# A change to a kernel

A Trainium2 kernel in raw Bass for eight cores. Each change is traced through the code before it is run; then its result is given, and at the end why.

## The inputs

From the reference program:

~~~python
kernel_name = 'mk_recurrent_d1_jaxref_1024_68e8c8'
def setup_inputs(seed: int = 0):
    np.random.seed(seed)
    _w = jnp.asarray
    def _L0_attn_setup():
        import jax, jax.numpy as jnp
        import numpy as np
        BASE = 10000.0
        NUM_HEADS = 16
        HEAD_DIM = 64
        def make_R(num_tokens, head_dim, base):
            pos = jnp.arange(num_tokens)
            rel = (pos[None, :] - pos[:, None]).astype(jnp.float32)
            pos_idx = jnp.arange(0, head_dim, 2).astype(jnp.float32)
            div_term = base ** (-pos_idx / head_dim)
            div2 = jnp.repeat(div_term, 2)
            angle_rates = rel[..., None] * div2
            even = jnp.arange(head_dim) % 2 == 0
            return jnp.where(even, jnp.sin(angle_rates), jnp.cos(angle_rates))
        key = jax.random.key(seed)
        ks = jax.random.split(key, 8)
        b, s, d_in, d_out = (4, 1024, 1024, 1024)
        h, hd = (NUM_HEADS, HEAD_DIM)
        scale = 0.02
        return {'x': jax.random.normal(ks[0], (b, s, d_in), jnp.float32), 'Wq': jax.random.normal(ks[1], (d_out, d_in), jnp.float32) * scale, 'Wk': jax.random.normal(ks[2], (d_out, d_in), jnp.float32) * scale, 'Wv': jax.random.normal(ks[3], (d_out, d_in), jnp.float32) * scale, 'Wo': jax.random.normal(ks[4], (d_out, d_out), jnp.float32) * scale, 'bo': jax.random.normal(ks[5], (d_out,), jnp.float32) * scale, 'u': jax.random.normal(ks[6], (h, hd), jnp.float32), 'v': jax.random.normal(ks[7], (h, hd), jnp.float32)}
    _L0_attn_in = _L0_attn_setup()
    def _L0_ffn_setup():
        import jax, jax.numpy as jnp
        import numpy as np
        D_MODEL, D_FF, N_EXPERTS, TOP_K = (1024, 4096, 8, 2)
        key = jax.random.key(seed)
        k0, k1, k2, k3 = jax.random.split(key, 4)
        x = jax.random.normal(k0, (2, 2048, D_MODEL), dtype=jnp.float32)
        Wg = jax.random.normal(k1, (D_MODEL, N_EXPERTS), dtype=jnp.float32) * 0.02
        W1 = jax.random.normal(k2, (N_EXPERTS, D_MODEL, D_FF), dtype=jnp.float32) * 0.02
        b1 = jnp.zeros((N_EXPERTS, D_FF), dtype=jnp.float32)
        W2 = jax.random.normal(k3, (N_EXPERTS, D_FF, D_MODEL), dtype=jnp.float32) * 0.02
        b2 = jnp.zeros((N_EXPERTS, D_MODEL), dtype=jnp.float32)
        return {'x': x, 'Wg': Wg, 'W1': W1, 'b1': b1, 'W2': W2, 'b2': b2}
    _L0_ffn_in = _L0_ffn_setup()
    _d = {
        "L0_attn_x": _L0_attn_in["x"],
        "L0_attn_Wq": _L0_attn_in["Wq"],
        "L0_attn_Wk": _L0_attn_in["Wk"],
        "L0_attn_Wv": _L0_attn_in["Wv"],
        "L0_attn_Wo": _L0_attn_in["Wo"],
        "L0_attn_bo": _L0_attn_in["bo"],
        "L0_attn_u": _L0_attn_in["u"],
        "L0_attn_v": _L0_attn_in["v"],
        "L0_ffn_Wg": _L0_ffn_in["Wg"],
        "L0_ffn_W1": _L0_ffn_in["W1"],
        "L0_ffn_b1": _L0_ffn_in["b1"],
        "L0_ffn_W2": _L0_ffn_in["W2"],
        "L0_ffn_b2": _L0_ffn_in["b2"],
    }
    _x0 = _d["L0_attn_x"]
    _d["L0_attn_x"] = jax.random.normal(jax.random.fold_in(jax.random.key(seed), 1), (16, 2048, 1024), dtype=_x0.dtype)
    del _x0
    return _d
~~~

## The kernel

This version passes the check below. Parts that the changes do not touch are left out, as marked.

~~~python
import contextlib
import numpy as np
import concourse.bass as bass
import concourse.mybir as mybir
from concourse.bass_utils import run_bass_kernel_spmd
F32 = mybir.dt.float32
BF16 = mybir.dt.bfloat16
U32 = mybir.dt.uint32
AF = mybir.ActivationFunctionType
ALU = mybir.AluOpType
AX = mybir.AxisListType
NB = 2
S = 2048
D = 1024
H = 16
HD = 64
HP = H // 2
NE = 8
DF = 4096
T = NB * S
NTT = T // 128
NDT = D // 128
EXP_BIAS = -20.0
NU = NB * HP
UPB = 8
UPU = 64
NUNIT = NU * UPU
FILL = ("K0", "Q0", "S0", "K1", "Q1", "S1", "K2", "Q2", "S2", "K3", "Q3", "S3",
        "V0", "V1", "V2", "V3", "V4", "V5", "V6", "V7")
FILL_END = (16, 32, 42, 50, 66, 76, 84, 100, 110, 118, 134, 140, 144, 152, 160, 168, 176, 184, 192, 200)
NG = len(FILL)
# ... lines 32 to 37 stand in the diff
    names = []
    for name, end in zip(FILL, FILL_END):
        if U == NU - 1 and name[0] == "V":
            continue
        before = (end if U < NU - 1 or name != "S3" else 136) - (1 if name[0] == "V" else 2)
# ... lines 43 to 45 left out
BLK = 256
RT = BLK // 128
NBLK = (2 * T + NE * (BLK - 1)) // BLK
NCH = NBLK * 4
# ... lines 50 to 62 stand in the diff
    x_d = dram("x", (T, D), F32, "ExternalInput")
    wqT_d = dram("wqT", (D, D), F32, "ExternalInput")
    wkT_d = dram("wkT", (D, D), F32, "ExternalInput")
    wvT_d = dram("wvT", (D, D), F32, "ExternalInput")
# ... lines 67 to 69 left out
    ucol_d = dram("ucol", (128, HP), F32, "ExternalInput")
    vcol_d = dram("vcol", (128, HP), F32, "ExternalInput")
    tcc_d = dram("tcc", (128, S), F32, "ExternalInput")
    tsn_d = dram("tsn", (128, S), F32, "ExternalInput")
# ... lines 74 to 80 stand in the diff
    w2_d = dram("w2", (NE, DF, D), F32, "ExternalInput")
    btab_d = dram("btab", (NE * 128, 32 + D), F32, "ExternalInput")
    out_d = dram("out", (T, D), F32, "ExternalOutput")
    wvbf_hbm = dram("wvbf_scr", (D, D), BF16, "Internal")
    w1_hbm = dram("w1_scr", (NE * 4 * 128, 8 * 1024), BF16, "Internal")
# ... lines 86 to 92 stand in the diff
        es.enter_context(nc.allow_low_precision(
            reason="bf16 matmul operands with fp32 accumulation; bf16 staging within measured tolerance"))
        def sem(name):
            return es.enter_context(nc.semaphore(name))
        d_cst_sp = sem("d_cst_sp")
        d_cst_gp = sem("d_cst_gp")
        d_wg = sem("d_wg")
        d_idn = sem("d_idn")
        d_wvbf = sem("d_wvbf")
        d_x = [sem(f"d_x{i}") for i in range(4)]
# ... lines 103 to 111 stand in the diff
        d_w1 = [sem(f"d_w1_{i}") for i in range(4)]
        d_w2 = [sem(f"d_w2_{i}") for i in range(4)]
        d_xsT = [sem("d_xsT0"), sem("d_xsT1")]
# ... lines 115 to 122 left out
        v_self = sem("v_self")
        v_cst = sem("v_cst")
# ... lines 125 to 128 left out
        v_O = sem("v_O")
        v_route = sem("v_route")
        a_self = sem("a_self")
        a_xh = sem("a_xh")
        a_xnf = sem("a_xnf")
# ... lines 134 to 138 left out
        t_gate = sem("t_gate")
        t_rank = sem("t_rank")
        t_grp = sem("t_grp")
        t_score = sem("t_score")
        t_av = sem("t_av")
        a_exp = sem("a_exp")
        v_grp = sem("v_grp")
# ... lines 146 to 151 stand in the diff
        v_y = sem("v_y")
        t_s = sem("t_s")
        a_t1 = sem("a_t1")
# ... lines 155 to 159 left out
        def sb_in(stack):
            def sb(name, shape, dt):
                return stack.enter_context(nc.sbuf_tensor(name, list(shape), dt))
            return sb
        sb = sb_in(es)
        ones1 = sb("ones1", (1, 128), BF16)
        cst = sb("cst", (128, 2), F32)
        w1c = sb("w1c", (128, NTT), F32)
        w2c = sb("w2c", (128, NTT), F32)
        pos1 = sb("pos1", (128, NTT), U32)
# ... lines 170 to 176 stand in the diff
            xnT = sb2("xnT", (128, NDT * T), BF16)
            wqT_b = sb2("wqT_b", (128, NDT * D), BF16)
            wkT_b = sb2("wkT_b", (128, NDT * D), BF16)
            wvq = [sb2(f"wvq{i}", (128, NDT * 256), BF16) for i in range(2)]
# ... lines 181 to 188 stand in the diff
            ident = sb2("ident_s", (128, 128), BF16)
            wg_f = sb2("wg_f", (128, NDT * NE), F32)
            wg_hl = sb2("wg_hl", (128, NDT * 2 * NE), BF16)
            ltri = sb2("ltri_s", (128, 128), BF16)
            ones = sb2("ones_s", (128, 128), BF16)
            rtab = sb2("rtab_s", (128, C_END), F32)
            esP1 = contextlib.ExitStack()
            with esP1:
# ... lines 197 to 205 stand in the diff
                r_lo = sbp("r_lo", (128, NTT * NE), F32)
                r_lg = sbp("r_lg", (128, NTT * NE), F32)
                r_eq = sbp("r_eq", (128, NTT * NE), F32)
                r_o1 = sbp("r_o1", (128, NTT * NE), F32)
                r_o2 = sbp("r_o2", (128, NTT * NE), F32)
                r_lg2 = sbp("r_lg2", (128, NTT * NE), F32)
                r_o = sbp("r_o", (128, (NTT + 1) * NE), BF16)
                r_pos = sbp("r_pos", (128, (NTT + 1) * NE), F32)
                r_m1 = sbp("r_m1", (128, NTT), F32)
                r_m2 = sbp("r_m2", (128, NTT), F32)
# ... lines 216 to 223 left out
                r_es = sbp("r_es", (128, NBLK), F32)
                r_es2 = sbp("r_es2", (128, NBLK), F32)
                r_same = sbp("r_same", (128, NBLK), F32)
                r_esg = sbp("r_esg", (128, NBLK), F32)
            Qbuf = [[sb2(f"Qbuf{u}_{i}", (128, S), BF16) for i in range(2)] for u in range(2)]
            vaug = [sb2(f"vaug{i}", (128, 2 * 16 * 192), BF16) for i in range(2)]
            z_sb = [sb2(f"z_sb{i}", (128, 512), BF16) for i in range(2)]
            t1c = [sb2(f"t1c{i}", (128, 512), BF16) for i in range(2)]
# ... lines 232 to 236 left out
            psA_ = [es2.enter_context(nc.psum_tensor(f"psA_{i}", [128, 512], F32)) for i in range(2)]
            psP_ = [es2.enter_context(nc.psum_tensor(f"psP_{i}", [128, 512], F32)) for i in range(2)]
# ... lines 239 to 241 left out
            psR = psA_[1][:, 0:(NTT + 1) * NE]
        es3 = contextlib.ExitStack()
        with es3:
# ... lines 245 to 254 left out
            psH = [es3.enter_context(nc.psum_tensor(f"psH{i}", [128, 512], F32)) for i in range(NPH)]
            psO = [es3.enter_context(nc.psum_tensor(f"psO{i}", [128, D], F32)) for i in range(RT)]
        es4 = contextlib.ExitStack()
        with es4:
# ... lines 259 to 272 left out
            psS = [es4.enter_context(nc.psum_tensor(f"psS{i}", [128, D], F32)) for i in range(4)]
        N_CST_SP = 6 * 16
        N_CST_GP = 8 * 16
        block = es.enter_context(nc.Block())
        @block.sync
        def _(sp):
            def x_load(g):
                if g >= 4:
                    sp.wait_ge(a_xnf, g - 3)
                sp.dma_start(out=xt[g % 4][:], in_=x_d[g * 128:(g + 1) * 128, :]).then_inc(d_x[g % 4], 16)
# ... lines 283 to 287 left out
            x_load(2)
            x_load(3)
            sp.dma_start(out=ucol[:], in_=ucol_d).then_inc(d_cst_sp, 16)
            sp.dma_start(out=vcol[:], in_=vcol_d).then_inc(d_cst_sp, 16)
# ... lines 292 to 309 stand in the diff
                qi = n % 4
# ... lines 311 to 316 stand in the diff
                    sp.wait_ge(t_f, 32 * (k - 1))
                for r in range(RT):
# ... lines 319 to 334 stand in the diff
                    xs_load(1)
                sp.wait_ge(v_ctx, 8 * (U + 1))
                sp.dma_start(out=ctx_hbm[hp * 128:(hp + 1) * 128, b * S:(b + 1) * S],
# ... lines 338 to 347 left out
            for i in range(2):
                sp.wait_ge(d_ctx[i], 16 * (NU // 2))
# ... lines 350 to 374 left out
        def _(gp):
            for w_sb_, w_d_ in ((wkT_b, wkT_d), (wqT_b, wqT_d)):
                gp.wait_ge(a_xnf, 4)
                gp.dma_start(out=w_sb_.ap().rearrange("p (dt n) -> p dt n", dt=NDT),
                             in_=w_d_.rearrange("(dt p) n -> p dt n", p=128)).then_inc(d_cst_gp, 16)
            gp.dma_start(out=tcc[:], in_=tcc_d).then_inc(d_cst_gp, 16)
            gp.dma_start(out=tsn[:], in_=tsn_d).then_inc(d_cst_gp, 16)
# ... lines 382 to 414 stand in the diff
                if k >= 2:
                    gp.wait_ge(d_xsT[k % 2], 32 * (k // 2))
                for r in range(RT):
                    gp.indirect_dma_start(out=xg[k % 2][:, r * D:(r + 1) * D], out_offset=None, in_=xn_hbm,
                                          in_offset=bass.IndirectOffsetOnAxis(ap=idxt[:, RT * k + r:RT * k + r + 1], axis=0),
                                          ).then_inc(d_xg[k % 2], 16)
            wlim = gp.to_reg(NE * 4 * 128 - 1)
            def w1_gather(c):
                k, fq = c // 4, c % 4
                if fq == 0:
# ... lines 425 to 427 left out
                    gp.indirect_dma_start(out=bt[k % 2][:], out_offset=None, in_=btab_d,
                                          in_offset=bass.IndirectOffsetOnAxis(ap=idxb[:, k:k + 1], axis=0),
# ... lines 430 to 432 left out
                gp.indirect_dma_start(out=W1r[fq][:], out_offset=None, in_=w1_hbm,
                                      in_offset=bass.IndirectOffsetOnAxis(ap=idxw[:, c:c + 1], axis=0),
                                      bounds_check=wlim, oob_is_err=False).then_inc(d_w1[fq], 16)
            def w2_gather(c):
                k, fq = c // 4, c % 4
                if k >= 1:
                    gp.wait_ge(t_s2, RT * (c - 3))
                gp.indirect_dma_start(out=W2r[fq][:], out_offset=None, in_=w2_hbm,
                                      in_offset=bass.IndirectOffsetOnAxis(ap=idxw[:, c:c + 1], axis=0),
# ... lines 442 to 451 stand in the diff
                    gp.wait_ge(t_av, NUNIT)
                w1_gather(c)
                w2_gather(c - 2)
                if c % 4 == 3 and c // 4 + 2 < NBLK:
# ... lines 456 to 460 left out
            gp.wait_ge(v_y, RT * NBLK)
            gp.wait_ge(d_ctx[0], 16 * (NU // 2))
            gp.wait_ge(d_ctx[1], 16 * (NU // 2))
            gp.dma_start(out=woT_b.ap().rearrange("p (dt n) -> p dt n", dt=NDT),
                         in_=woT_d.rearrange("(dt p) n -> p dt n", p=128)).then_inc(d_wo, 16)
            gp.wait_ge(d_ys[0], 16 * ((NBLK + 1) // 2))
            gp.wait_ge(d_ys[1], 16 * (NBLK // 2))
            for i in range(NTT):
# ... lines 469 to 471 left out
                gp.indirect_dma_start(out=y1[i % 3][:], out_offset=None, in_=ys_hbm,
                                      in_offset=bass.IndirectOffsetOnAxis(ap=pos1[:, i:i + 1], axis=0),
                                      ).then_inc(d_y1[i % 3], 16)
                gp.indirect_dma_start(out=y2[i % 3][:], out_offset=None, in_=ys_hbm,
                                      in_offset=bass.IndirectOffsetOnAxis(ap=pos2[:, i:i + 1], axis=0),
                                      ).then_inc(d_y2[i % 3], 16)
        @block.tensor
        def _(pe):
# ... lines 480 to 487 left out
            def hi_transpose(g):
                pe.wait_ge(a_xh, g + 1)
# ... lines 490 to 497 left out
            for g in range(NTT):
# ... lines 499 to 504 left out
                              wg_hl[:, dt * 16:(dt + 1) * 16], start=(dt == 0), stop=False)
                pe.wait_ge(a_lo, g + 1)
                for dt in range(NDT):
# ... lines 508 to 533 stand in the diff
                                   xnT[:, t0:t0 + 512], start=(dt == 0), stop=(dt == NDT - 1))
                    if dt == NDT - 1:
                        mm.then_inc(t_grp, 1)
                    yield 2
                    if kind == "K" and idx > 0 and dt == 3:
# ... lines 539 to 558 stand in the diff
                                       wvq[P % 2][:, dt * 256:(dt + 1) * 256],
                                       start=(dt == 0), stop=(dt == NDT - 1))
# ... lines 561 to 575 stand in the diff
            def scores(n):
                U, r = n // UPU, n % UPU
                ig, hh, jp = r // 16, (r // 8) % 2, r % 8
# ... lines 579 to 585 stand in the diff
                                   Kbuf[U % 2][hh][:, (2 * jp + s) * 128:(2 * jp + s + 1) * 128],
                                   Qbuf[U % 2][hh][:, ig * 512:(ig + 1) * 512], start=True, stop=True)
                mm.then_inc(t_score, 1)
            def attend(n):
# ... lines 590 to 594 left out
                for s in range(2):
                    jt = 2 * jp + s
                    v0 = (U % 2) * 3072 + jt * 192 + 64 * hh
# ... lines 598 to 605 stand in the diff
            scores(1)
            for U in range(NU):
                nxt = fill(U + 1) if U + 1 < NU else None
                spent = 0
                for r in range(UPU):
                    n = U * UPU + r
# ... lines 612 to 617 stand in the diff
            def s1(c):
                k = c // 4
                if c % 4 == 0:
                    pe.wait_ge(d_xsT[k % 2], 16 * RT * (k // 2 + 1))
                pe.wait_ge(d_w1[c % 4], 16 * (k + 1))
                for ft in range(8):
# ... lines 624 to 626 left out
                    for dt in range(NDT):
                        mm = pe.matmul(psH[n % NPH][:, 0:BLK],
# ... lines 629 to 631 left out
                    mm.then_inc(t_f, 1)
            def s2(c):
# ... lines 634 to 636 left out
                if c == 0:
                    pe.wait_ge(v_ctx, 8 * NU)
                if c % 4 == 0 and k > 0:
                    pe.wait_ge(v_y, RT * k)
                for rt in range(RT):
                    for ft in range(8):
                        for half in range(2):
                            mm = pe.matmul(psO[rt][:, half * 512:(half + 1) * 512],
# ... lines 645 to 658 left out
            for i in range(NTT):
# ... lines 660 to 668 left out
                for hp in range(HP):
                    for half in range(2):
                        mm = pe.matmul(psS[i % 4][:, half * 512:(half + 1) * 512],
# ... lines 672 to 676 left out
        def _(act):
            act.wait_ge(v_cst, 1)
            step = 0
            def lo_evac(g):
                act.wait_ge(t_lo, g + 1)
                if g >= 2:
                    act.wait_ge(t_gate, g - 1)
                act.activation(loT[g % 2][:], psL[g % 2], AF.Copy).then_inc(a_lo, 1)
            for g in range(NTT):
                r = rs[g % 2]
                act.wait_ge(v_stat, g + 1)
                if g >= 2:
                    act.wait_ge(a_xnf, g - 1)
                act.activation(r[:, 0:1], mv[g % 3][:, 1:2], AF.Ln, bias=cst[:, 0:1], scale=1.0).then_inc(a_self, 1)
                step += 1
                act.wait_ge(a_self, step)
                act.activation(r[:, 1:2], r[:, 0:1], AF.Exp, bias=0.0, scale=-0.5).then_inc(a_self, 1)
                step += 1
                act.wait_ge(a_self, step)
                act.activation(r[:, 2:3], mv[g % 3][:, 2:3], AF.Copy, scale=r[:, 1:2]).then_inc(a_self, 1)
# ... lines 697 to 699 left out
                if g >= 3:
                    act.wait_ge(d_xn[g % 3], 16 * (g // 3))
                    act.wait_ge(t_hi, g - 2)
                    act.wait_ge(v_xl, g - 2)
                act.activation(xh[g % 3][:], xt[g % 4][:], AF.Identity, bias=r[:, 2:3], scale=r[:, 1:2]).then_inc(a_xh, 1)
                if g >= 2:
                    act.wait_ge(v_xl, g - 1)
                act.activation(xnf[g % 2][:], xt[g % 4][:], AF.Identity, bias=r[:, 2:3],
                               scale=r[:, 1:2]).then_inc(a_xnf, 1)
# ... lines 709 to 716 stand in the diff
                    act.wait_ge(t_av, n - 2)
                act.activation(exp_sb[n % 3][:], psS_[n % 2][:], AF.Exp, bias=cst[:, 1:2]).then_inc(a_exp, 1)
            act.wait_ge(t_av, NUNIT)
            for c in range(NCH):
# ... lines 721 to 725 left out
                for ft in range(8):
# ... lines 727 to 729 left out
                    act.activation(hb[c % 3][:, ft * BLK:(ft + 1) * BLK], psH[n % NPH][:, 0:BLK], AF.Relu,
                                   bias=bt[k % 2][:, f:f + 1]).then_inc(a_h, 1)
            act.wait_ge(v_y, RT * NBLK)
            act.wait_ge(t_s2, RT * NCH)
            act.wait_ge(d_ys[0], 16 * ((NBLK + 1) // 2))
            act.wait_ge(d_ys[1], 16 * (NBLK // 2))
            act.wait_ge(d_ctx[0], 16 * (NU // 2))
            act.wait_ge(d_ctx[1], 16 * (NU // 2))
            for i in range(NTT):
# ... lines 739 to 741 left out
                act.activation(t1[i % 2][:], y1[i % 3][:], AF.Copy, scale=w1c[:, i:i + 1]).then_inc(a_t1, 1)
# ... lines 743 to 746 left out
        @block.vector
        def _(v):
            v.memset(ones1[:], 1.0)
# ... lines 750 to 756 stand in the diff
            def split_wg(step):
                wgf3 = wg_f.ap().rearrange("p (dt e) -> p dt e", e=NE)
                whl3 = wg_hl.ap().rearrange("p (dt e) -> p dt e", e=2 * NE)
# ... lines 760 to 765 left out
            def lo_part(g):
                v.wait_ge(a_xnf, g + 1)
# ... lines 768 to 773 left out
                v.tensor_tensor(xl[g % 2][:], xnf[g % 2][:], xh[g % 3][:], ALU.subtract).then_inc(v_xl, 1)
            for g in range(NTT):
# ... lines 776 to 781 left out
                if g >= 3:
                    v.wait_ge(a_xnf, g - 2)
# ... lines 784 to 864 left out
            v.tensor_tensor(cmps, r_eb.ap().unsqueeze(1).to_broadcast([128, NBLK, NE]),
                            rtab[:, C_SIO:C_IOW].rearrange("p (s e) -> p s e", e=NE), ALU.is_le).then_inc(v_self, 1)
# ... lines 867 to 869 left out
            v.tensor_tensor(e3(r_lg), r_pos[:, 0:NTT * NE].rearrange("p (t e) -> p t e", e=NE),
                            r_base.ap().unsqueeze(1).to_broadcast(SH), ALU.add).then_inc(v_self, 1)
            step += 1
            v.wait_ge(v_self, step)
            v.tensor_scalar(r_es2[:], r_es[:], float(NE - 1), None, ALU.min).then_inc(v_self, 1)
# ... lines 875 to 877 left out
            v.tensor_tensor(r_same[:, 1:NBLK], r_es2[:, 1:NBLK], r_es2[:, 0:NBLK - 1], ALU.is_equal).then_inc(v_self, 1)
# ... lines 879 to 882 left out
            v.tensor_tensor(r_lg2[:], r_o2[:], r_lg[:], ALU.mult).then_inc(v_self, 1)
            step += 1
            v.wait_ge(v_self, step)
            v.reduce_sum(r_m1[:], e3(r_lo), axis=AX.X)
            v.reduce_sum(r_m2[:], e3(r_lg2), axis=AX.X)
# ... lines 888 to 896 stand in the diff
            v.tensor_copy(idxb[:], r_es[:]).then_inc(v_route, 1)
            for i in range(3):
                v.wait_ge(d_xn[i], 16 * ((NTT - 1 - i) // 3 + 1))
            for L in range(2):
                v.memset(vaug[L].ap().rearrange("p (j c) -> p j c", c=192)[:, :, 64:128], 1.0)
            def evac(U, name):
                hp, kind, idx = U % HP, name[0], int(name[1])
                ps = psP_[0] if kind == "K" else psP_[1]
                sl = slice(idx * 512, (idx + 1) * 512)
                Kb, Qb = Kbuf[U % 2], Qbuf[U % 2]
                v.wait_ge(t_grp, pos(U, name))
                if idx == 0 and U >= 2:
                    v.wait_ge(t_score, UPU * (U - 1))
                if kind == "K":
                    v.tensor_copy(Kb[0][0:64, sl], ps[0:64, :])
                    v.tensor_copy(Kb[1][64:128, sl], ps[64:128, :]).then_inc(v_grp, 1)
                elif kind == "Q":
                    v.tensor_scalar(z_sb[idx % 2][:], ps[:], vcol[:, hp:hp + 1], None, ALU.add).then_inc(v_z, 1)
# ... lines 915 to 925 stand in the diff
                va = vaug[P % 2].ap().rearrange("p (u j c) -> p u j c", u=2, j=16)
                ps = psP_[jt % 2][:, 0:256].rearrange("p (u h c) -> p u h c", u=2, h=2)
                v.wait_ge(t_grp, count)
                if jt == 0 and P >= 2:
                    v.wait_ge(t_av, UPU * (2 * P - 2))
                v.tensor_copy(va[:, :, jt, 0:64], ps[:, :, 0, :])
                v.tensor_copy(va[:, :, jt, 128:192], ps[:, :, 1, :]).then_inc(v_grp, 1)
            def drain(U, name):
                if name[0] == "V":
# ... lines 935 to 949 stand in the diff
                        continue
                    B = m // UPB
                    BU, hh, ig = B // 8, B % 2, (B % 8) // 2
                    o, oc = 64 * hh, 64 * (1 - hh)
                    if part == 0:
                        v.wait_ge(t_av, m + 1)
# ... lines 956 to 959 left out
                    else:
# ... lines 961 to 963 left out
                        v.tensor_tensor(ctx_buf[BU % 2][o:o + 64, ig * 512:(ig + 1) * 512],
                                        psA_[B % 2][o:o + 64, :], rec[o:o + 64, :], ALU.mult).then_inc(v_ctx, 1)
            v.wait_ge(a_exp, NUNIT)
            v.wait_ge(t_av, NUNIT)
            for k in range(NBLK):
# ... lines 969 to 971 left out
                for rt in range(RT):
                    v.wait_ge(t_s2, RT * (4 * k + 3) + rt + 1)
                    v.tensor_tensor(ysb[k % 2][:, rt * D:(rt + 1) * D], psO[rt][:], bt[k % 2][:, 32:32 + D],
                                    ALU.add).then_inc(v_y, 1)
# ... lines 976 to 1006 left out
def host_prep(inputs):
# ... lines 1008 to 1018 left out
    consts = {
# ... lines 1020 to 1025 left out
    ucol = np.zeros((128, HP), np.float32)
    vcol = np.zeros((128, HP), np.float32)
# ... lines 1028 to 1039 left out
    consts["tcc"] = f(np.tile(cos_t, (4, 1)))
# ... lines 1041 to 1051 left out
    rtab = np.zeros((128, C_END), np.float32)
    rtab[:, C_KEY:C_THR] = np.tile(8.0 - np.arange(NE), NTT)[None]
    rtab[:, C_THR:C_TRI] = np.tile(BLK * np.arange(KB), NE)[None]
    rtab[:, C_TRI:C_SIO] = np.tril(np.ones((NE, NE))).reshape(1, -1)
# ... lines 1056 to 1064 stand in the diff
def kernel(**inputs):
    import ml_dtypes
    consts, xs = host_prep(inputs)
# ... lines 1068 to 1073 stand in the diff
    res = run_bass_kernel_spmd(nc, in_maps, core_ids=list(range(8)))
    outs = [r["out"].reshape(NB, S, D) for r in res.results]
    return np.concatenate(outs, 0)
~~~

## The check

Each version is built for the chip and then run in the instruction-level simulator with its race detector on. The run must end, and the outputs must be finite and agree with the reference within bounds. A version can fail by a data race, a semaphore race, a deadlock, NaN or inf, wrong values, a read of memory that it has not written, or a refusal by the build. The simulator fills memory that was never written with NaN and refuses most reads of bytes that still belong to an earlier tile.

## Change 1, to the kernel above

~~~diff
--- before.py
+++ after.py
@@ -32,6 +32,10 @@
 FILL_UNITS = 58
 def pos(U, name):
     return 8 + U * NG + FILL.index(name) + 1
+def vpos(U, name):
+    return 4 + (U - 1) * NG + FILL.index(name) + 1
+def apos(name):
+    return 8 + [f for f in FILL if f[0] != "S"].index(name) + 1
 def target(U, r):
     return min(FILL_END[-1] if U < NU - 1 else 136, FILL_END[-1] * (r + 1) // FILL_UNITS)
 def done_in(U, r):
@@ -50,13 +54,17 @@
 NPH = 8 - 2 * RT
 KB = -(-T // BLK)
 XROWS = NBLK * BLK
+NSL = XROWS // 128
+HOT = 128 + 2 * NSL
+WV_AT = 24
 C_KEY = 0
 C_THR = C_KEY + NTT * NE
 C_TRI = C_THR + NE * KB
 C_SIO = C_TRI + NE * NE
 C_IOW = C_SIO + NBLK * NE
 C_IOB = C_IOW + NCH
-C_END = C_IOB + NBLK
+C_TT = C_IOB + NBLK
+C_END = C_TT + NTT
 def build(nc):
     def dram(name, shape, dt, kind):
         return nc.dram_tensor(name, list(shape), dt, kind=kind).ap()
@@ -74,7 +82,7 @@
     pab_d = dram("pab", (64, S), F32, "ExternalInput")
     ident_d = dram("ident", (128, 128), BF16, "ExternalInput")
     ltri_d = dram("ltri", (128, 128), BF16, "ExternalInput")
-    tokid_d = dram("tokid", (128, NTT), U32, "ExternalInput")
+    iota_d = dram("iota", (128, 128), BF16, "ExternalInput")
     rtab_d = dram("rtab", (128, C_END), F32, "ExternalInput")
     wg_d = dram("wg", (D, NE), F32, "ExternalInput")
     w1_d = dram("w1", (NE, D, DF), F32, "ExternalInput")
@@ -86,7 +94,6 @@
     w2_hbm = dram("w2_scr", (NE * 4 * 128, 8 * 1024), BF16, "Internal")
     xn_hbm = dram("xn_scr", (T, D), BF16, "Internal")
     ctx_hbm = dram("ctx_scr", (D, T), BF16, "Internal")
-    tok_hbm = dram("tok_scr", (XROWS, 1), U32, "Internal")
     ys_hbm = dram("ys_scr", (XROWS, D), BF16, "Internal")
     es = contextlib.ExitStack()
     with es:
@@ -103,9 +110,6 @@
         d_xn = [sem(f"d_xn{i}") for i in range(3)]
         d_wv = [sem("d_wv0"), sem("d_wv1")]
         d_ctx = [sem("d_ctx0"), sem("d_ctx1")]
-        d_fill = sem("d_fill")
-        d_sc = sem("d_sc")
-        d_tok = sem("d_tok")
         d_xg = [sem("d_xg0"), sem("d_xg1")]
         d_cv = [sem(f"d_cv{i}") for i in range(8)]
         d_bt = [sem("d_bt0"), sem("d_bt1")]
@@ -146,6 +150,12 @@
         v_z = sem("v_z")
         v_qs = sem("v_qs")
         v_ctx = sem("v_ctx")
+        a_grp = sem("a_grp")
+        a_z = sem("a_z")
+        v_dec = sem("v_dec")
+        v_hot = sem("v_hot")
+        t_inv = sem("t_inv")
+        v_idx = sem("v_idx")
         t_f = sem("t_f")
         t_s2 = sem("t_s2")
         a_h = sem("a_h")
@@ -170,7 +180,7 @@
         pos2 = sb("pos2", (128, NTT), U32)
         idxw = sb("idxw", (128, NCH), U32)
         idxb = sb("idxb", (128, NBLK), U32)
-        idxt = sb("idxt", (128, XROWS // 128), U32)
+        idxt = sb("idxt", (128, NSL), U32)
         es2 = contextlib.ExitStack()
         with es2:
             sb2 = sb_in(es2)
@@ -181,8 +191,9 @@
             tcc = sb2("tcc_s", (128, S), BF16)
             tsn = sb2("tsn_s", (128, S), BF16)
             Kbuf = [[sb2(f"Kbuf{u}_{i}", (128, S), BF16) for i in range(2)] for u in range(2)]
-            ztok = sb2("ztok", (128, XROWS // 128), U32)
-            tokid = sb2("tokid_s", (128, NTT), U32)
+            iota = sb2("iota_s", (128, 128), BF16)
+            rowf = sb2("rowf", (128, 2 * NSL), F32)
+            slot = [sb2(f"slot{i}", (128, 2 * NTT), F32) for i in range(3)]
             ucol = sb2("ucol_s", (128, HP), F32)
             vcol = sb2("vcol_s", (128, HP), F32)
             pswap = sb2("pswap_s", (128, 128), BF16)
@@ -197,9 +208,10 @@
                 sbp = sb_in(esP1)
                 xt = [sbp(f"xt{i}", (128, D), F32) for i in range(4)]
                 xnf = [sbp(f"xnf{i}", (128, D), F32) for i in range(2)]
-                xh = [sbp(f"xh{i}", (128, D), BF16) for i in range(3)]
                 xl = [sbp(f"xl{i}", (128, D), BF16) for i in range(2)]
                 loT = [sbp(f"loT{i}", (128, NDT * 128), BF16) for i in range(2)]
+                xh = [sbp(f"xh{i}", (128, D), BF16) for i in range(3)]
+                sbp("gap", (128, 2240), F32)
                 bnst = sbp("bnst", (128, 12), F32)
                 mv = [sbp(f"mv{i}", (128, 4), F32) for i in range(3)]
                 rs = [sbp(f"rs{i}", (128, 4), F32) for i in range(2)]
@@ -292,18 +304,7 @@
             sp.dma_start(out=pswap[:], in_=pswap_d).then_inc(d_cst_sp, 16)
             sp.dma_start(out=ltri[:], in_=ltri_d).then_inc(d_cst_sp, 16)
             sp.dma_start(out=rtab[:], in_=rtab_d).then_inc(d_cst_sp, 16)
-            sp.dma_start(out=tokid[:], in_=tokid_d).then_inc(d_cst_sp, 16)
-            for g in range(NTT):
-                sp.wait_ge(a_xh, g + 1)
-                sp.dma_start(out=xn_hbm[g * 128:(g + 1) * 128, :], in_=xh[g % 3][:]).then_inc(d_xn[g % 3], 16)
-                if g + 4 < NTT:
-                    x_load(g + 4)
-            sp.wait_ge(v_cst, 1)
-            sp.dma_start(out=tok_hbm.rearrange("(p r) o -> p (r o)", p=128), in_=ztok[:]).then_inc(d_fill, 16)
-            sp.wait_ge(d_wvbf, 16)
-            for i in range(3):
-                sp.wait_ge(d_xn[i], 16 * ((NTT - 1 - i) // 3 + 1))
-            sp.wait_ge(t_gate, NTT)
+            sp.dma_start(out=iota[:], in_=iota_d).then_inc(d_cst_sp, 16)
             def wv_load(n):
                 if n >= 2:
                     sp.wait_ge(t_grp, pos(2 * (n - 2), "V7"))
@@ -311,6 +312,15 @@
                 sp.dma_start(out=wvq[n % 2].ap().rearrange("p (dt n) -> p dt n", dt=NDT),
                              in_=wvbf_hbm.rearrange("(dt p) n -> p dt n", p=128)[:, :, qi * 256:(qi + 1) * 256],
                              ).then_inc(d_wv[n % 2], 16)
+            for g in range(NTT):
+                if g == WV_AT:
+                    sp.wait_ge(d_wvbf, 16)
+                    wv_load(0)
+                    wv_load(1)
+                sp.wait_ge(a_xh, g + 1)
+                sp.dma_start(out=xn_hbm[g * 128:(g + 1) * 128, :], in_=xh[g % 3][:]).then_inc(d_xn[g % 3], 16)
+                if g + 4 < NTT:
+                    x_load(g + 4)
             def xs_load(k):
                 sp.wait_ge(d_xg[k % 2], 32 * (k // 2 + 1))
                 if k >= 2:
@@ -319,16 +329,10 @@
                     sp.dma_start_transpose(
                         out=xsT[k % 2].ap().rearrange("p (dt t) -> p dt t", dt=NDT)[:, :, r * 128:(r + 1) * 128],
                         in_=xg[k % 2][:, r * D:(r + 1) * D]).then_inc(d_xsT[k % 2], 16)
-            wv_load(0)
-            wv_load(1)
             for U in range(NU):
                 b, hp = U // HP, U % HP
                 if U % 2 == 0 and U // 2 + 2 < NU // 2:
                     wv_load(U // 2 + 2)
-                if U == 10:
-                    sp.wait_ge(d_sc, 16 * 2 * NTT)
-                    sp.dma_start(out=idxt[:], in_=tok_hbm.rearrange("(r p) o -> p (r o)", p=128),
-                                 allow_slow_non_contiguous=True).then_inc(d_tok, 16)
                 if U == NU - 1:
                     sp.wait_ge(v_qs, 4 * NU)
                     xs_load(0)
@@ -382,33 +386,21 @@
             for u in range(2):
                 gp.dma_start(out=Kbuf[u][0][64:128, :], in_=pab_d).then_inc(d_cst_gp, 16)
                 gp.dma_start(out=Kbuf[u][1][0:64, :], in_=pab_d).then_inc(d_cst_gp, 16)
-            gp.wait_ge(a_xnf, 20)
+            gp.wait_ge(a_xnf, 12)
             gp.dma_start(out=wvbf_hbm, in_=wvT_d).then_inc(d_wvbf, 16)
-            def scatter(g):
-                gp.indirect_dma_start(out=tok_hbm, out_offset=bass.IndirectOffsetOnAxis(ap=pos1[:, g:g + 1], axis=0),
-                                      in_=tokid[:, g:g + 1], in_offset=None).then_inc(d_sc, 16)
-                gp.indirect_dma_start(out=tok_hbm, out_offset=bass.IndirectOffsetOnAxis(ap=pos2[:, g:g + 1], axis=0),
-                                      in_=tokid[:, g:g + 1], in_offset=None).then_inc(d_sc, 16)
             gp.wait_ge(a_xnf, NTT - 4)
             for n in range(NE * 4):
                 e, fq = n // 4, n % 4
-                if n == 4:
-                    gp.wait_ge(d_fill, 16)
-                    gp.wait_ge(v_route, 1)
                 if n >= 4:
                     gp.wait_ge(d_cv[(2 * n) % 8], 16 * (n // 4))
                 gp.dma_start(out=w1_hbm[n * 128:(n + 1) * 128, :].rearrange("p (dt f) -> p dt f", dt=NDT),
                              in_=w1_d[e].rearrange("(dt p) f -> p dt f", p=128)[:, :, fq * 1024:(fq + 1) * 1024],
                              ).then_inc(d_cv[(2 * n) % 8], 16)
-                if 4 <= n < 20:
-                    scatter(2 * (n - 4))
                 if n >= 4:
                     gp.wait_ge(d_cv[(2 * n + 1) % 8], 16 * (n // 4))
                 gp.dma_start(out=w2_hbm[n * 128:(n + 1) * 128, :].rearrange("p (ft d) -> p ft d", ft=8),
                              in_=w2_d[e].rearrange("(ft p) d -> p ft d", p=128)[:, fq * 8:(fq + 1) * 8, :],
                              ).then_inc(d_cv[(2 * n + 1) % 8], 16)
-                if 4 <= n < 20:
-                    scatter(2 * (n - 4) + 1)
             for i in range(8):
                 gp.wait_ge(d_cv[i], 16 * NE)
             def x_gather(k):
@@ -442,10 +434,10 @@
                                       bounds_check=wlim, oob_is_err=False).then_inc(d_w2[fq], 16)
             gp.wait_ge(t_grp, pos(NU - 1, "S3"))
             gp.wait_ge(t_score, UPU * (NU - 1))
-            gp.wait_ge(d_tok, 16)
-            x_gather(0)
             w1_gather(0)
             w1_gather(1)
+            gp.wait_ge(v_idx, 1)
+            x_gather(0)
             x_gather(1)
             for c in range(2, NCH):
                 if c == 4:
@@ -508,26 +500,21 @@
                     mm = pe.matmul(psG[:, g * 16:(g + 1) * 16], loT[g % 2][:, dt * 128:(dt + 1) * 128],
                                    wg_hl[:, dt * 16:(dt + 1) * 16], start=False, stop=(dt == NDT - 1))
                 mm.then_inc(t_gate, 1)
-            pe.wait_ge(d_cst_sp, N_CST_SP)
-            pe.wait_ge(v_O, 1)
-            pe.matmul(psR.rearrange("p (t e) -> p t e", e=NE), ones[:],
-                      r_o[:, NTT * NE:(NTT + 1) * NE].unsqueeze(1).to_broadcast([128, NTT + 1, NE]),
-                      start=True, stop=False)
-            for t in range(NTT):
-                pe.matmul(psR[:, (t + 1) * NE:(NTT + 1) * NE].rearrange("p (t e) -> p t e", e=NE), ones[:],
-                          r_o[:, t * NE:(t + 1) * NE].unsqueeze(1).to_broadcast([128, NTT - t, NE]),
-                          start=False, stop=False)
-            mm = pe.matmul(psR, ltri[:], r_o[:], start=False, stop=True)
-            mm.then_inc(t_rank, 1)
-            pe.wait_ge(d_cst_gp, N_CST_GP)
+            def wait_evac(U, name):
+                if U > 0 or (U == 0 and name[0] == "S"):
+                    pe.wait_ge(v_grp, vpos(U, name) if U > 0 else int(name[1]) + 1)
+                elif U == 0:
+                    pe.wait_ge(a_grp, apos(name))
+                else:
+                    pe.wait_ge(a_grp, int(name[1]) + 1)
             def project(kind, U, idx):
                 b, hp = U // HP, U % HP
                 w_b = wkT_b if kind == "K" else wqT_b
                 ps = psP_[0] if kind == "K" else psP_[1]
                 if kind == "K":
-                    pe.wait_ge(v_grp, pos(U, f"K{idx - 1}") if idx > 0 else pos(U - 1, "V6"))
+                    wait_evac(U, f"K{idx - 1}") if idx > 0 else wait_evac(U - 1, "V6")
                 else:
-                    pe.wait_ge(v_grp, pos(U, f"S{idx - 1}") if idx > 0 else pos(U - 1, "V7"))
+                    wait_evac(U, f"S{idx - 1}") if idx > 0 else wait_evac(U - 1, "V7")
                 for dt in range(NDT):
                     t0 = dt * T + b * S + idx * 512
                     mm = pe.matmul(ps[:], w_b[:, dt * D + hp * 128: dt * D + (hp + 1) * 128],
@@ -539,20 +526,24 @@
                         swap(U, idx - 1)
                         yield 2
             def swap(U, idx):
-                pe.wait_ge(v_z, 4 * U + idx + 1)
-                pe.wait_ge(v_grp, pos(U, f"Q{idx}"))
+                if U > 0:
+                    pe.wait_ge(v_z, 4 * (U - 1) + idx + 1)
+                else:
+                    pe.wait_ge(a_z, idx + 1)
+                wait_evac(U, f"Q{idx}")
                 pe.matmul(psP_[1][:], pswap[:], z_sb[idx % 2][:], start=True, stop=True).then_inc(t_grp, 1)
-            def value(P, half, prev):
+            def value(P, half):
                 if half == 0:
                     pe.wait_ge(d_wv[P % 2], 16 * (P // 2 + 1))
                 b = P // (HP // 2)
+                U = 2 * P - 1 + half
                 for i in range(8):
                     jt = 8 * half + i
                     ps = psP_[i % 2]
-                    if prev > 0:
-                        pe.wait_ge(v_grp, prev if i == 0 else prev + 1 + i)
-                    elif i >= 2:
-                        pe.wait_ge(v_grp, i - 1)
+                    if i >= 2:
+                        wait_evac(U, f"V{i - 2}")
+                    elif U >= 0:
+                        wait_evac(U, "K3" if i == 0 else "S3")
                     for dt in range(NDT):
                         t0 = dt * T + b * S + jt * 128
                         mm = pe.matmul(ps[:, 0:256], xnT[:, t0:t0 + 128],
@@ -561,15 +552,15 @@
                         if dt == NDT - 1:
                             mm.then_inc(t_grp, 1)
                         yield 1
-                        if i == 0 and dt == 3 and prev > 0:
-                            swap(2 * P - 1 + half, 3)
+                        if i == 0 and dt == 3 and U >= 0:
+                            swap(U, 3)
                             yield 2
             def fill(U):
                 for idx in range(4):
                     yield from project("K", U, idx)
                     yield from project("Q", U, idx)
                 if U < NU - 1:
-                    yield from value((U + 1) // 2, (U + 1) % 2, pos(U, "K3"))
+                    yield from value((U + 1) // 2, (U + 1) % 2)
                 else:
                     swap(U, 3)
                     yield 2
@@ -579,7 +570,7 @@
                 if n >= 2:
                     pe.wait_ge(a_exp, n - 1)
                 if r == 0:
-                    pe.wait_ge(v_grp, pos(U, "V7") if U < NU - 1 else pos(U, "S3"))
+                    wait_evac(U, "V7" if U < NU - 1 else "S3")
                     pe.wait_ge(v_qs, 4 * (U + 1))
                 for s in range(2):
                     mm = pe.matmul(psS_[n % 2][:, s * 512:(s + 1) * 512],
@@ -598,8 +589,27 @@
                     mm = pe.matmul(psA_[B % 2][:], vaug[(U // 2) % 2][:, v0:v0 + 128],
                                    exp_sb[n % 3][:, s * 512:(s + 1) * 512], start=(jt == 0), stop=(jt == 15))
                 mm.then_inc(t_av, 1)
-            for _ in value(0, 0, 0):
+            def invert(r):
+                pe.wait_ge(v_hot, r + 1)
+                for e in range(4 * r, 4 * r + 4):
+                    o = (e % 16) * HOT
+                    mm = pe.matmul(psP_[0][:, 0:2 * NSL], vaug[0][:, o:o + 128], vaug[0][:, o + 128:o + HOT],
+                                   start=(e == 0), stop=(e == 2 * NTT - 1))
+                mm.then_inc(t_inv, 1)
+            for _ in value(0, 0):
                 pass
+            pe.wait_ge(d_cst_sp, N_CST_SP)
+            pe.wait_ge(v_O, 1)
+            pe.matmul(psR.rearrange("p (t e) -> p t e", e=NE), ones[:],
+                      r_o[:, NTT * NE:(NTT + 1) * NE].unsqueeze(1).to_broadcast([128, NTT + 1, NE]),
+                      start=True, stop=False)
+            for t in range(NTT):
+                pe.matmul(psR[:, (t + 1) * NE:(NTT + 1) * NE].rearrange("p (t e) -> p t e", e=NE), ones[:],
+                          r_o[:, t * NE:(t + 1) * NE].unsqueeze(1).to_broadcast([128, NTT - t, NE]),
+                          start=False, stop=False)
+            mm = pe.matmul(psR, ltri[:], r_o[:], start=False, stop=True)
+            mm.then_inc(t_rank, 1)
+            pe.wait_ge(d_cst_gp, N_CST_GP)
             for _ in fill(0):
                 pass
             scores(0)
@@ -612,6 +622,8 @@
                     if n + 2 < NUNIT:
                         scores(n + 2)
                     attend(n)
+                    if U == NU - 1 and r < 2 * NTT // 4:
+                        invert(r)
                     while nxt is not None and spent < target(U + 1, r):
                         spent += next(nxt)
             pe.wait_ge(a_exp, NUNIT)
@@ -709,8 +721,38 @@
                 if g >= 1:
                     lo_evac(g - 1)
             lo_evac(NTT - 1)
+            def evac_v0(jt, count):
+                va = vaug[0].ap().rearrange("p (u j c) -> p u j c", u=2, j=16)
+                ps = psP_[jt % 2][:, 0:256].rearrange("p (u h c) -> p u h c", u=2, h=2)
+                act.wait_ge(t_grp, count)
+                act.activation(va[:, :, jt, 0:64], ps[:, :, 0, :], AF.Copy)
+                act.activation(va[:, :, jt, 128:192], ps[:, :, 1, :], AF.Copy).then_inc(a_grp, 1)
+            act.wait_ge(t_gate, NTT)
+            act.wait_ge(d_cst_sp, N_CST_SP)
+            for i in range(8):
+                evac_v0(i, i + 1)
             act.wait_ge(v_dif, 1)
             act.activation(r_ex[:], r_d[:], AF.Exp).then_inc(a_ex, 1)
+            for i in range(3):
+                act.wait_ge(d_xn[i], 16 * ((NTT - 1 - i) // 3 + 1))
+            for name in FILL:
+                kind, idx = name[0], int(name[1])
+                sl = slice(idx * 512, (idx + 1) * 512)
+                if kind == "K":
+                    act.wait_ge(t_grp, pos(0, name))
+                    act.activation(Kbuf[0][0][0:64, sl], psP_[0][0:64, :], AF.Copy)
+                    act.activation(Kbuf[0][1][64:128, sl], psP_[0][64:128, :], AF.Copy).then_inc(a_grp, 1)
+                elif kind == "Q":
+                    act.wait_ge(t_grp, pos(0, name))
+                    if idx >= 2:
+                        act.wait_ge(v_grp, idx - 1)
+                        act.wait_ge(t_grp, pos(0, f"S{idx - 2}"))
+                    act.activation(z_sb[idx % 2][:], psP_[1][:], AF.Identity, bias=vcol[:, 0:1]).then_inc(a_z, 1)
+                    act.activation(Qbuf[0][0][0:64, sl], psP_[1][0:64, :], AF.Identity, bias=ucol[0:64, 0:1])
+                    act.activation(Qbuf[0][1][64:128, sl], psP_[1][64:128, :], AF.Identity,
+                                   bias=ucol[64:128, 0:1]).then_inc(a_grp, 1)
+                elif kind == "V":
+                    evac_v0(8 + idx, pos(0, name))
             for n in range(NUNIT):
                 act.wait_ge(t_score, n + 1)
                 if n >= 3:
@@ -750,7 +792,6 @@
             v.memset(ones[:], 1.0)
             v.memset(cst[:, 0:1], 1e-5)
             v.memset(cst[:, 1:2], EXP_BIAS)
-            v.memset(ztok[:], 0)
             v.memset(r_o[:, NTT * NE:(NTT + 1) * NE], 0.0).then_inc(v_cst, 1)
             v.wait_ge(v_cst, 1)
             step = 0
@@ -888,9 +929,11 @@
             v.scalar_tensor_tensor(r_cmp[:, 0:NCH].rearrange("p (s f) -> p s f", f=4),
                                    r_esg.ap().unsqueeze(2).to_broadcast([128, NBLK, 4]), 512.0,
                                    rtab[:, C_IOW:C_IOB].rearrange("p (s f) -> p s f", f=4), ALU.mult, ALU.add)
-            v.scalar_tensor_tensor(r_es[:], r_es2[:], 128.0, rtab[:, C_IOB:C_END], ALU.mult, ALU.add).then_inc(v_self, 1)
-            step += 1
-            v.wait_ge(v_self, step)
+            v.scalar_tensor_tensor(r_es[:], r_es2[:], 128.0, rtab[:, C_IOB:C_TT], ALU.mult, ALU.add).then_inc(v_self, 1)
+            step += 1
+            v.wait_ge(v_self, step)
+            v.tensor_copy(slot[0][:, 0:NTT], r_m1[:])
+            v.tensor_copy(slot[0][:, NTT:2 * NTT], r_m2[:])
             v.tensor_copy(pos1[:], r_m1[:])
             v.tensor_copy(pos2[:], r_m2[:])
             v.tensor_copy(idxw[:], r_cmp[:, 0:NCH])
@@ -915,11 +958,11 @@
                     v.tensor_scalar(Qb[0][0:64, sl], ps[0:64, :], ucol[0:64, hp:hp + 1], None, ALU.add)
                     v.tensor_scalar(Qb[1][64:128, sl], ps[64:128, :], ucol[64:128, hp:hp + 1], None,
                                     ALU.add).then_inc(v_grp, 1)
-                    v.wait_ge(v_z, 4 * U + idx + 1)
+                    v.wait_ge(v_z, 4 * (U - 1) + idx + 1)
                     v.tensor_tensor(t1c[idx % 2][:], z_sb[idx % 2][:], tcc[:, sl], ALU.mult)
                 else:
                     v.tensor_tensor(t2s[:], ps[:], tsn[:, sl], ALU.mult).then_inc(v_grp, 1)
-                    v.wait_ge(v_grp, pos(U, name))
+                    v.wait_ge(v_grp, vpos(U, name) if U > 0 else idx + 1)
                     v.tensor_tensor(Qb[0][64:128, sl], t1c[idx % 2][0:64, :], t2s[0:64, :], ALU.add)
                     v.tensor_tensor(Qb[1][0:64, sl], t1c[idx % 2][64:128, :], t2s[64:128, :], ALU.add).then_inc(v_qs, 1)
             def evac_v(P, jt, count):
@@ -935,15 +978,54 @@
                     evac_v((U + 1) // 2, 8 * ((U + 1) % 2) + int(name[1]), pos(U, name))
                 else:
                     evac(U, name)
-            for i in range(8):
-                evac_v(0, i, i + 1)
-            for name in FILL:
-                drain(0, name)
+            for idx in range(4):
+                v.wait_ge(a_z, idx + 1)
+                v.tensor_tensor(t1c[idx % 2][:], z_sb[idx % 2][:], tcc[:, idx * 512:(idx + 1) * 512], ALU.mult)
+                evac(0, f"S{idx}")
+            def decode(step):
+                v.tensor_scalar(slot[2][:], slot[0][:], 1.0 / 128.0, -127.0 / 256.0, ALU.mult, ALU.add).then_inc(v_self, 1)
+                v.wait_ge(v_self, step + 1)
+                v.tensor_scalar(slot[1][:], slot[2][:], 8388608.0, None, ALU.add).then_inc(v_self, 1)
+                v.wait_ge(v_self, step + 2)
+                v.tensor_scalar(slot[2][:], slot[1][:], -8388608.0, None, ALU.add).then_inc(v_self, 1)
+                v.wait_ge(v_self, step + 3)
+                v.scalar_tensor_tensor(slot[1][:], slot[2][:], -128.0, slot[0][:], ALU.mult, ALU.add).then_inc(v_dec, 1)
+                return step + 3
+            def one_hot(r):
+                v.wait_ge(v_dec, 1)
+                if r == 0:
+                    v.wait_ge(t_av, UPU * (NU - 2))
+                if r >= 4:
+                    v.wait_ge(t_inv, r - 3)
+                for e in range(4 * r, 4 * r + 4):
+                    o = (e % 16) * HOT
+                    g = e % NTT
+                    v.tensor_scalar(vaug[0][:, o:o + 128], iota[:], slot[1][:, e:e + 1], None, ALU.is_equal)
+                    v.tensor_scalar(vaug[0][:, o + 128:o + 128 + NSL], iota[:, 0:NSL], slot[2][:, e:e + 1],
+                                    rtab[:, C_TT + g:C_TT + g + 1], ALU.is_equal, ALU.mult)
+                    oh = v.tensor_scalar(vaug[0][:, o + 128 + NSL:o + HOT], iota[:, 0:NSL], slot[2][:, e:e + 1],
+                                         rtab[:, C_IOB:C_IOB + 1], ALU.is_equal, ALU.mult)
+                oh.then_inc(v_hot, 1)
+            def row_list(step):
+                v.wait_ge(t_inv, 2 * NTT // 4)
+                v.tensor_copy(rowf[:], psP_[0][:, 0:2 * NSL]).then_inc(v_self, 1)
+                v.wait_ge(v_self, step + 1)
+                v.scalar_tensor_tensor(rowf[:, 0:NSL], rowf[:, 0:NSL], 128.0, rowf[:, NSL:2 * NSL],
+                                       ALU.mult, ALU.add).then_inc(v_self, 1)
+                v.wait_ge(v_self, step + 2)
+                v.tensor_copy(idxt[:], rowf[:, 0:NSL]).then_inc(v_idx, 1)
+                return step + 2
             for n in range(NUNIT + 4):
                 U, r = n // UPU, n % UPU
                 if U + 1 < NU:
                     for name in done_in(U + 1, r):
                         drain(U + 1, name)
+                if U == NU - 1 and r == 0:
+                    step = decode(step)
+                if U == NU - 1 and r < 2 * NTT // 4:
+                    one_hot(r)
+                if U == NU - 1 and r == 2 * NTT // 4 + 1:
+                    step = row_list(step)
                 for part in range(3):
                     m = n - 1 - part
                     if m < 0 or m % UPB != UPB - 1 or m >= NUNIT:
@@ -1056,9 +1138,9 @@
     rtab[:, C_SIO:C_IOW] = np.repeat(np.arange(NBLK), NE)[None]
     p = np.arange(128)[:, None]
     rtab[:, C_IOW:C_IOB] = np.tile(128 * np.arange(4), NBLK)[None] + p
-    rtab[:, C_IOB:C_END] = p
+    rtab[:, C_IOB:C_TT] = p
+    rtab[:, C_TT:C_END] = np.arange(NTT)[None]
     consts["rtab"] = f(rtab)
-    consts["tokid"] = f((128 * np.arange(NTT)[None] + p).astype(np.uint32))
     x = np.asarray(inputs["L0_attn_x"], np.float32)
     xs = [f(x[i * NB:(i + 1) * NB].reshape(T, D)) for i in range(8)]
     return consts, xs
@@ -1068,6 +1150,7 @@
     consts["ident"] = np.eye(128).astype(ml_dtypes.bfloat16)
     consts["pswap"] = np.eye(128)[np.arange(128) ^ 32].astype(ml_dtypes.bfloat16)
     consts["ltri"] = np.triu(np.ones((128, 128)), 1).astype(ml_dtypes.bfloat16)
+    consts["iota"] = np.tile(np.arange(128), (128, 1)).astype(ml_dtypes.bfloat16)
     nc = bass.Bass("TRN2", target_bir_lowering=False)
     build(nc)
     in_maps = [dict(consts, x=x) for x in xs]
~~~

### Trace

1. Hunks in order.
 - Helpers `vpos`, `apos`; constants `NSL`, `HOT`, `WV_AT`, `C_TT`.
 - DRAM: `iota_d` replaces `tokid_d`; `tok_hbm` goes.
 - Semaphores: `d_fill`, `d_sc`, `d_tok` go; `a_grp`, `a_z`, `v_dec`, `v_hot`, `t_inv`, `v_idx` arrive.
 - SBUF: `iota`, `rowf`, `slot` replace `ztok`, `tokid`; `xh` moves and a `gap` is added.
 - SP: `wv_load(0)`, `wv_load(1)` move into the tile loop; scratch fill and index load go.
 - Pool: scatters go; `x_gather(0)` waits on `v_idx`.
 - PE: `value(0, 0)` moves before the rank matmuls; `invert` uses `psP_[0]`.
 - ACT: takes unit 0's K, Q, V evacuations.
 - DVE: `decode`, `one_hot`, `row_list` build `idxt`.
 - Host: rtab column, `iota`.

2. Sizes. `NBLK` = (8192 + 2040)//256 = 39, `XROWS` = 9984, `NSL` = 78, `HOT` = 284. The `vaug[0]` scratch needs 16·284 = 4544 of 6144 columns. `psP_[0]` takes 156 of 512 columns, one bank. SBUF growth is small: iota 256 B + rowf 624 B + slots 768 B + rtab 128 B against 440 B removed. `N_CST_SP` stays 6·16, iota standing for tokid.

3. Does ACT write `vaug[0]` over live phase-1 data? Phase-1 offsets: xt 0–16384, xnf to 24576, xl to 28672, loT to 32768, xh to 38912, gap (2240·4) to 47872. Over them: Qbuf 0–16384, vaug[0] to 28672, vaug[1] to 40960, z_sb to 43008, t1c to 45056. So vaug[0] covers exactly xnf and xl. `act.wait_ge(t_gate, NTT)` implies every lo gate matmul is done, hence every xl transpose and every xnf subtraction. Qbuf covers xt, written after `t_gate` too; z_sb lies in the gap, clear of the `r_*` scratch. vaug[1] meets xh first through DVE's memset, after the `d_xn` waits. Closed.

4. Does `value(0, 0)` clobber `psG` before routing reads it? It writes `psP_[0]`, `psP_[1]`; the lines defining psG and psL are left out, so that aliasing cannot be settled. `psR` is in `psA_[1]`, apart from psP.

5. Unit 0 counts. `value(0, 0)` has U = -1: i = 2 waits `a_grp` ≥ 1, i = 7 waits ≥ 6; ACT increments once per tile. K0 waits `wait_evac(-1, "V6")`, 7; Q0 waits 8. `apos`: K0 = 9, Q0 = 10, K3 = 15, V7 = 24, matching ACT's order with S skipped. DVE's S0–S3 give `v_grp` 1–4; unit 1's K0 is `vpos` = 5. `v_z` starts with unit 1, so 4·(U-1)+idx+1 fits. For z_sb reuse, ACT waits `v_grp` ≥ idx-1 (S evacuated, hence DVE's earlier z read issued before it and completed) and `t_grp` for the swap. Counts agree, with no cycle: PE's swap(0,0) needs `a_z` 1, and ACT's Q0 needs only `t_grp`.

6. Does attend read the ones columns before the memset? `scores` at r = 0 waits `v_qs` ≥ 4, incremented by DVE after the memsets. Ordered.

7. wvq loads. SP at g = 24 waits `d_wvbf`; Pool issues that after `a_xnf` ≥ 12. Tiles up to 27 are already loaded, so no cycle forms. wvq is not overlaid by phase-1 scratch.

8. Pool. The removed `v_route` wait guarded idxw; now `t_grp` ≥ pos(15,"S3") covers it, since PE got there through DVE's later `v_grp`. The es3 addresses are left out, so whether bt or W1r touch iota, slot or rowf in the last unit cannot be shown from the printed lines.

9. Scratch lifetime in unit 15. `one_hot(0)` waits `t_av` ≥ 64·14 = 896: units 12 and 13 are the last users of vaug[0]; 14 and 15 use vaug[1]. K3 of unit 15 was drained by DVE during unit 14, so `psP_[0]` is free. Trip r = 4 reuses slots 0–3 and waits `t_inv` ≥ 1; r = 15 waits 12, meaning invert(11) finished. `invert(r)` needs `v_hot` r+1; DVE's iteration r needs no later PE step. `row_list` at r = 17 waits `t_inv` 16, reached after r = 15. SP's `xs_load(0)` then gets its gather; the ctx store it follows is unit 14's. No deadlock. Start is only at e = 0, stop at e = 63, one group in its bank.

10. Operands. The `one_hot` scalars are fp32 [128,1]; token tile 0–31 and partition 0–127 are exact in bf16; each output cell has at most one contributor, because slots are unique. The product 128·g + p is exact in fp32. Legal and exact, provided the decode is.

11. Decode, with numbers. `slot[2] = q/128 - 127/256`. For q = 200: 1.5625 - 0.49609 = 1.06641. Adding 8388608.0 (2^23) lands above 2^23, where fp32 spacing is 1, giving 8388609; subtracting gives 1, correct. For q = 127: 0.49609 gives 8388608, so 0; correct. For q = 9983: 77.496 gives 77; correct.

12. Is the rounding also sound when the value is negative? For q = 0 it is -0.49609; the sum 8388607.50391 is below 2^23, where fp32 spacing is 0.5. It rounds to 8388607.5, and `-8388608.0` leaves -0.5, not 0. In general the value is (q - 63.5)/128 for q < 128; it goes to -0.5 when below -0.25. q = 31: -0.2539 gives -0.5. q = 32: -0.2461 gives 0. Each step is its own instruction with an F32 output tile, and the Trainium skill's VectorE page states the engine computes in fp32, so no wider intermediate saves it.

13. Follow it. For q = 0…31, `slot[2]` = -0.5 equals no iota entry, so the whole 78-wide one-hot and both products are zero. Those list cells stay 0, and `idxt` rows 0–31 of column 0 name token 0. (`slot[1]` becomes q + 64, but its matching rhs row is zero, so nothing else is disturbed.) Does any assignment have q in 0–31? The ranks come from strictly triangular `ltri` plus earlier tiles, hence start at 0; `pos1` from the same `r_m1` directly indexes ys rows, and block 0 begins at row 0. The hidden base lines are not shown, but with rows 0–255 as the first block, the first expert's tokens fill rows from 0; it has roughly 1024 of them.

14. Effect: on every core, 32 of the first expert's tokens have that expert computed on token 0's activations and then combined with their own weights. Values are finite. By input scales (1024-wide W1 and 4096-wide W2 at 0.02), an expert output is about 0.6 per element, so in about 0.8% of output rows the expert part is off by several tenths, far above bf16 noise. Only a very loose aggregate bound would miss it.

15. Weighing: synchronisation and lifetimes close on the printed lines; the unseen points are psG's bank and the es3 addresses. The certain fault is the 2^23 rounding constant, which fails for negative arguments on every schedule. The forecast is finite but wrong values.

Verdict before the run: it gives wrong values (chance of passing: 8 in 100).

### Result

The version failed with a data race.

~~~text
RaceCondition: Single-core race (core 0)
WRITE(t2s) without proper synchronization with prior op READ(t2s) which is DVE instruction #248, but this WRITE is only synchronized with DVE instructions through #247.
Prior Instruction I-36603 : DVE TensorTensor out=[dt.bfloat16@Qbuf0_0_set+131072:[[2048, 64], [1, 512]]] in=[dt.bfloat16@t1c0_set:[[512, 64], [1, 512]], dt.float32@t2s_set:[[512, 64], [1, 512]]] op=AluOpType.add 
Current Instruction I-36608 : DVE TensorTensor out=[dt.float32@t2s_set:[[512, 128], [1, 512]]] in=[dt.float32@psP_1_set:[[512, 128], [1, 512]], dt.bfloat16@tsn_s_set+512:[[2048, 128], [1, 512]]] op=AluOpType.mult  update:S[v_grp]++1
~~~

## Trying a fix

The message names two DVE instructions of unit 0: the current write of `t2s` at `tsn_s_set+512`, which is the multiply of `S1`, and the prior read, DVE instruction #248, which is the first add of `S0` into `Qbuf0_0` at partition 64. The wait on `v_grp` inside `evac(0, "S0")` proves only the multiply in front of the adds, #247. The old unit 0 then waited on `v_z`, raised by a later DVE instruction, which covered the adds. Change 1 gives z to ACT, and its new loop waits only on `a_z` and `t_grp`, which prove no DVE add. The repair makes DVE wait for `v_qs` of the previous chunk, raised by the second add. In later units `v_z` still covers this. Separately, step 12 holds: 8388608.0 rounds negative arguments to halves, so both constants become 12582912.0.

~~~diff
--- before.py
+++ after.py
@@ -981,4 +981,6 @@
             for idx in range(4):
                 v.wait_ge(a_z, idx + 1)
+                if idx > 0:
+                    v.wait_ge(v_qs, idx)
                 v.tensor_tensor(t1c[idx % 2][:], z_sb[idx % 2][:], tcc[:, idx * 512:(idx + 1) * 512], ALU.mult)
                 evac(0, f"S{idx}")
@@ -986,7 +988,7 @@
                 v.tensor_scalar(slot[2][:], slot[0][:], 1.0 / 128.0, -127.0 / 256.0, ALU.mult, ALU.add).then_inc(v_self, 1)
                 v.wait_ge(v_self, step + 1)
-                v.tensor_scalar(slot[1][:], slot[2][:], 8388608.0, None, ALU.add).then_inc(v_self, 1)
+                v.tensor_scalar(slot[1][:], slot[2][:], 12582912.0, None, ALU.add).then_inc(v_self, 1)
                 v.wait_ge(v_self, step + 2)
-                v.tensor_scalar(slot[2][:], slot[1][:], -8388608.0, None, ALU.add).then_inc(v_self, 1)
+                v.tensor_scalar(slot[2][:], slot[1][:], -12582912.0, None, ALU.add).then_inc(v_self, 1)
                 v.wait_ge(v_self, step + 3)
                 v.scalar_tensor_tensor(slot[1][:], slot[2][:], -128.0, slot[0][:], ALU.mult, ALU.add).then_inc(v_dec, 1)
~~~

Before chunk idx, exactly idx increments of `v_qs` stand earlier in DVE order, so the wait cannot deadlock and proves both adds that read `t2s`. With 12582912.0 every sum lies where fp32 spacing is 1, so slot 0 gives 0 and slot 127 still gives 0. No space or count changes. The remaining risk is a hidden second fault: the left-out es3 addresses may put an early gather over `iota`, `slot` or the one-hot scratch before `v_idx`. Chance of passing: 72 in 100.

The patched version passed the check.

The run confirms the `v_qs` wait; the patched version was not run on a chip. The wait cures the `t2s` race; placed before the `t1c` multiply, it also orders that multiply after the adds, which the race does not need; a wait just before the `t2s` write would do. "waits only on `a_z` and `t_grp`" leaves out `evac`'s `v_grp` wait. No run tested the 12582912.0 lines alone. The es3 worry was a guess at left-out lines.

## Why change 1 failed

The rule is the message's: a write must be synchronized with the earlier reads of the same buffer, and a wait on the count raised by the multiply covers nothing issued after it. DVE's queue is in order, so a count raised by the second add covers both. Before the change, the z write that followed the adds on DVE raised `v_z`, and the wait on it covered them.

On a chip, the Trainium skill's VectorE page gives a trn2 model of held instructions that makes the `t1c` multiply start after every earlier DVE instruction: its `z_sb` input starts in quadrant 0, and the last SBUF read started in quadrant 2. By that model only the checker objects; this was not run.

The trace in hindsight. Step 5 left a gap; its counts are right. It recounted `a_grp`, `v_grp`, `v_z` and the reuse of `z_sb` and ended "Counts agree, with no cycle", but never followed `t2s`. It did not ask what replaced the order that the removed `drain(0, name)` had. `t2s[:]` has no index, so it is one buffer, and no wait in the new loop covered its last readers. Step 15's "synchronisation and lifetimes close on the printed lines" is therefore false.

Steps 12 to 15 made the rounding constant the certain fault. The arithmetic stands: for q = 0, 8388607.50391 rounds to 8388607.5 and leaves -0.5. The failing run stopped at the race and says nothing of the values, and the patched version changed the constants together with the wait. So no printed run shows that the constant alone would fail the check. Step 14's "Only a very loose aggregate bound would miss it" had no bound to compare with, so the inference from wrong rows to a failed check stays unproven.

To carry over. When a producer moves from one engine to another, list the waits that went with it and, for each buffer the remaining engine rewrites, name the wait that covers its last readers.
